# A change to a kernel

A Trainium2 kernel in raw Bass. Each change is traced through the code before it is run; then its result is given, and at the end why.

## The inputs

From the reference program:

~~~python
kernel_name = 'mk_decoder_postln_d1_seqx_r8_95b9ea'
~~~

The reference program's inputs, by name, type and shape:

~~~text
x: float32 [16, 56, 256]
ctx_2048: float32 [16, 1500, 256]
mask_BxS2_ik0: int32 [16, 1500]
L0_attn_Wq: float32 [256, 256]
L0_attn_bq: float32 [256]
L0_attn_Wk: float32 [256, 128]
L0_attn_bk: float32 [128]
L0_attn_Wv: float32 [256, 128]
L0_attn_bv: float32 [128]
L0_attn_Wo: float32 [256, 256]
L0_attn_bo: float32 [256]
L0_attn_Wr: float32 [256, 16]
L0_attn_br: float32 [16]
L0_xattn_Wq: float32 [256, 256]
L0_xattn_bq: float32 [256]
L0_xattn_Wk: float32 [256, 256]
L0_xattn_bk: float32 [256]
L0_xattn_Wv: float32 [256, 256]
L0_xattn_bv: float32 [256]
L0_xattn_Wo: float32 [256, 256]
L0_xattn_bo: float32 [256]
L0_xattn_ln_gamma: float32 [256]
L0_xattn_ln_beta: float32 [256]
L0_xattn_residual_scale: float32 []
L0_ffn_weight_up: float32 [1024, 256]
L0_ffn_weight_down: float32 [256, 1024]
L0_ffn_norm_weight: float32 [256]
L0_ffn_gamma: float32 [256]
~~~

## The kernel

This version passes the check below. Parts that the changes do not touch are left out, as marked.

~~~python
from contextlib import ExitStack
import numpy as np
import concourse.bass as bass
from concourse import mybir
F32 = mybir.dt.float32
F32R = mybir.dt.float32r
BF16 = mybir.dt.bfloat16
I32 = mybir.dt.int32
ALU = mybir.AluOpType
ACT = mybir.ActivationFunctionType
AX = mybir.AxisListType
B, SEQ, D = 16, 56, 256
CTX = 1500
NH, HD = 16, 16
NKV = 8
HID = 1024
TOPK = SEQ // 2
TILES = B // 2
SLOT = 64
KD = D // 128
CT = 125
NT = CTX // CT
NCH = 3
CH = CTX // NCH
TPC = NT // NCH
QUAD = 4 * SEQ
HQ = 2 * QUAD
SCALE = float(HD) ** -0.5
CLIP = 50.0
EXP_MAX = float(np.exp(np.float64(CLIP)))
EXP_MIN = float(np.exp(np.float64(-CLIP)))
NEG = -1e30
MAGIC = 1.5 * 2.0 ** 23
QB = 127.0
R_BQK, R_BO1, R_BO2, R_LNG, R_LNB, R_NW, R_FG = 0, 384, 640, 896, 1152, 1408, 1664
R_ALL = 1920
C_BV1, C_BQ2, C_BK2, C_BV2, C_BR, C_RS = 0, 2, 6, 8, 10, 11
C_ALL = 12
K_ID, K_D8, K_D4, K_DJ, K_DH, K_COS, K_SIN = 0, 128, 136, 140, 142, 158, 174
K_ALL = 190
LAG = 4
def spread(ap, axis, n):
    ap = ap.unsqueeze(axis)
    shape = list(ap.shape)
    shape[axis] = n
    return ap.to_broadcast(shape)
def build(nc, x, xT, ctxT, mask, w_qk, w_v, w_r, w_o, w_q2, w_k2, w_v2, w_o2, w_up, w_down,
          rows, cols, consts, out):
    with ExitStack() as ctx:
        def sb(name, shape, dt=F32):
            return ctx.enter_context(nc.sbuf_tensor(name, shape, dt))
        def sem(name):
            return ctx.enter_context(nc.semaphore(name))
        SC = ctx.enter_context(nc.psum_tensor("SC", [128, 2, 2, 512], F32))
        ACC = ctx.enter_context(nc.psum_tensor("ACC", [128, 2, 512], F32))
        W0 = ctx.enter_context(nc.psum_tensor("W0", [128, 512], F32))
        W1 = ctx.enter_context(nc.psum_tensor("W1", [128, 512], F32))
        W = [W0, W1]
        kc = sb("kc", [128, K_ALL])
        ident = kc[:, K_ID:K_ID + 128]
        d8 = kc[:, K_D8:K_D8 + 8]
        d4 = kc[:, K_D4:K_D4 + 4]
        dj = kc[:, K_DJ:K_DJ + 2]
        dh = kc[:, K_DH:K_DH + 16]
        rc = sb("rc", [128, R_ALL])
        cc = sb("cc", [128, C_ALL])
        ident_b = sb("ident_b", [128, 128], BF16)
        ones = sb("ones", [128, 64])
        ones_b = sb("ones_b", [64, 64], BF16)
        half = sb("half", [128, 1])
        mark = sb("mark", [1, 2])
        pbuf = sb("pbuf", [128, 4 * 2 * HQ])
        wqk, wv, wr, wo, wq2 = (
            pbuf[:, KD * o:KD * (o + n)].rearrange("p (k n) -> p k n", k=KD)
            for o, n in ((0, 384), (384, 128), (512, 32), (544, D), (800, 512)))
# ... lines 76 to 86 left out
        nbr = sb("nbr", [128, 1])
# ... lines 88 to 90 left out
        x1_all = sb("x1_all", [128, TILES, D])
        q2_all = sb("q2_all", [128, TILES, 4, 128])
# ... lines 93 to 96 left out
        kst = [sb(f"kst{i}", [128, 4, CTX], F32R) for i in range(2)]
# ... lines 98 to 103 left out
        raw = [v2[i][:, :, :].rearrange("p a n -> p (a n)") for i in range(2)]
        at = [0]
        def cut(n):
            i, o = at[0] // (NT * D), at[0] % (NT * D)
            if o + n > NT * D:
                i, o = i + 1, 0
            at[0] = i * NT * D + o + n
            return raw[i][:, o:o + n]
        xTt = cut(KD * 128).rearrange("p (k n) -> p k n", k=KD)
        xt = cut(D)
        xb = cut(D)
        qk = cut(384)
        rcos = cut(384)
        qkr = cut(384)
        er = cut(64)
        sg = [cut(SEQ + 4) for _ in range(3)]
        m8 = cut(8)
        qT = cut(256).rearrange("p (j n) -> p j n", j=2)
        pe = cut(2 * NKV * SLOT)
        pe4 = pe.rearrange("p (g j k) -> p g j k", g=NKV, j=2)[:, :, :, 0:SEQ]
        pe3 = pe.rearrange("p (h k) -> p h k", k=SLOT)[:, :, 0:SEQ]
        st_max = cut(16)
        st_sum = cut(16)
        st_rec = cut(16)
        oT = cut(256).rearrange("p (j n) -> p j n", j=2)
        y1 = cut(D)
        stats = cut(6)
        aggr = cut(2)
        veps = cut(1)
        rstd = cut(1)
        x1T = cut(256).rearrange("p (j n) -> p j n", j=2)
# ... lines 135 to 148 left out
        kbd = sb("kbd", [128, 2, NKV * SEQ])
        pT = sb("pT", [128, NKV, 128])
        vbd = sb("vbd", [128, 2, NKV, 32])
        negm = sb("negm", [64, SEQ], BF16)
        drop = sb("drop", [64, NH, SEQ], BF16)
# ... lines 154 to 167 left out
        x_in = sem("x_in")
        xT_in = sem("xT_in")
# ... lines 170 to 182 left out
        qk_ready = sem("qk_ready")
        rv_ready = sem("rv_ready")
        qk_biased = sem("qk_biased")
        er_ready = sem("er_ready")
        vbd_ready = sem("vbd_ready")
        rope_cos = sem("rope_cos")
        rope_sin = sem("rope_sin")
        roped = sem("roped")
        qT_ready = sem("qT_ready")
        kT_ready = sem("kT_ready")
        qT_copied = sem("qT_copied")
        kbd_ready = sem("kbd_ready")
        sig_plus = sem("sig_plus")
        sig_ready = sem("sig_ready")
        top8 = sem("top8")
        top8_out = sem("top8_out")
        negm_ready = sem("negm_ready")
        drop_ready = sem("drop_ready")
        s1_ready = sem("s1_ready")
        s1_max = sem("s1_max")
        s1_sub = sem("s1_sub")
        p1_exp = sem("p1_exp")
        p1_sum = sem("p1_sum")
        p1_rec = sem("p1_rec")
        p1_norm = sem("p1_norm")
        pT_ready = sem("pT_ready")
        pT_copied = sem("pT_copied")
        oT_ready = sem("oT_ready")
        oT_copied = sem("oT_copied")
        o1_ready = sem("o1_ready")
        xb_ready = sem("xb_ready")
        y1_ready = sem("y1_ready")
        y1_stats = sem("y1_stats")
        y1_aggr = sem("y1_aggr")
        y1_veps = sem("y1_veps")
        y1_rstd = sem("y1_rstd")
        x1_ready = sem("x1_ready")
        x1T_ready = sem("x1T_ready")
        x1T_copied = sem("x1T_copied")
        q2_ready = sem("q2_ready")
        q2_copied = sem("q2_copied")
# ... lines 224 to 263 left out
        def _(sp):
# ... lines 265 to 282 left out
            def load_context(b, c, slot):
                sp.dma_start(craw[:, slot, :, :],
                             ctxT[bass.ds(b, 1), :, c * CH:(c + 1) * CH].rearrange(
                                 "o (k p) n -> p (o k) n", p=128)).then_inc(c_in[c], 16)
# ... lines 287 to 290 left out
            sp.dma_start(xTt, xT[:, 0:128].rearrange("(k p) n -> p k n", p=128)).then_inc(xT_in, 16)
            sp.dma_start(xt, x[0, :, :]).then_inc(x_in, 16)
            with sp.Fori(1, TILES) as t:
                sp.wait_ge(rv_ready, t)
                sp.dma_start(xTt, xT[:, bass.ds(t * 128, 128)].rearrange(
                    "(k p) n -> p k n", p=128)).then_inc(xT_in, 16)
                sp.wait_ge(xb_ready, t)
                sp.dma_start(xt, x[bass.ds(t, 1), :, :].rearrange("o p n -> p (o n)")).then_inc(x_in, 16)
            def next_chunks(b, par, first=0):
                for c in range(first, NCH):
                    sp.wait_ge(clo_ready, b * NCH + (c - 1))
                    load_context(b, c, (par * NCH + c) % 2)
# ... lines 303 to 314 left out
        def _(te):
            te.wait_ge(set_ones, 3)
            te.wait_ge(wq_abs, 2)
            te.matmul(W0[0:64, 0:2], ones[:, :], wsum[:, :], start=True, stop=True).then_inc(den_ready, 1)
            te.matmul(W0[64:128, 0:2], ones[:, :], wsum[:, :], start=True, stop=True).then_inc(wq_sum, 1)
            te.wait_ge(wq_mean, 1)
            def stage1(t):
                te.wait_ge(xT_in, t * 16 + 16)
                for k in range(KD):
                    mm = te.matmul(W0[:, 0:384], xTt[:, k, :], wqk[:, k, :], start=k == 0, stop=k == KD - 1)
                mm.then_inc(qk_ready, 1)
                for b in range(2):
                    for k in range(KD):
                        te.matmul(W1[32 * b:32 * b + 32, 0:SLOT], wr[:, k, :],
                                  xTt[:, k, SLOT * b:SLOT * b + SLOT], start=k == 0, stop=k == KD - 1)
                for b in range(2):
                    for k in range(KD):
                        for j in range(2):
                            mm = te.matmul(W1[SLOT * j:SLOT * j + SLOT, 128 + 128 * b:256 + 128 * b],
                                           xTt[:, k, SLOT * b:SLOT * b + SLOT],
                                           wv[:, k, :], start=k == 0, stop=k == KD - 1)
                mm.then_inc(rv_ready, 1)
                te.wait_ge(roped, t + 1)
                for j in range(2):
                    mm = te.transpose(W0[:, 128 * j:128 * j + 128], qkr[:, 128 * j:128 * j + 128], ident)
                mm.then_inc(qT_ready, 1)
                te.wait_ge(er_ready, t + 1)
                te.wait_ge(vbd_ready, t * 2 + 2)
                te.transpose(W1[:, 0:128], qkr[:, 256:384], ident).then_inc(kT_ready, 1)
                te.wait_ge(qT_copied, t + 1)
                te.wait_ge(kbd_ready, t * 2 + 2)
                te.wait_ge(drop_ready, t + 1)
                for j in range(2):
                    for b in range(2):
                        o = W[j][SLOT * b:SLOT * b + SLOT, 0:NKV * SEQ]
                        te.matmul(o, qT[:, j, SLOT * b:SLOT * b + SLOT], kbd[:, b, :], start=True, stop=False)
                        mm = te.matmul(o, ones_b[32 * b:32 * b + 32, :],
                                       drop[32 * b:32 * b + 32, NKV * j:NKV * j + NKV, :],
                                       start=False, stop=True)
                    mm.then_inc(s1_ready, 1)
                te.wait_ge(s1_sub, t * 2 + 2)
                te.wait_ge(p1_norm, t + 1)
                for g in range(NKV):
                    mm = te.transpose(W[g // 4][:, 128 * (g % 4):128 * (g % 4) + 128],
                                      pe[:, 128 * g:128 * g + 128], ident)
                    if g % 4 == 3:
                        mm.then_inc(pT_ready, 1)
                te.wait_ge(pT_copied, t * 2 + 2)
                for g in range(NKV):
                    for b in range(2):
                        c = 128 * (g // 4) + SLOT * b
                        mm = te.matmul(W0[32 * (g % 4):32 * (g % 4) + 32, c:c + SLOT], vbd[:, b, g, :],
                                       pT[:, g, SLOT * b:SLOT * b + SLOT], start=True, stop=True)
                mm.then_inc(oT_ready, 1)
                te.wait_ge(oT_copied, t * 2 + 2)
                for k in range(KD):
                    mm = te.matmul(W1[:, 0:D], oT[:, k, :], wo[:, k, :], start=k == 0, stop=k == KD - 1)
                mm.then_inc(o1_ready, 1)
                te.wait_ge(x1_ready, t * 2 + 2)
                for j in range(KD):
                    mm = te.transpose(W0[:, 128 * j:128 * j + 128], y1[:, 128 * j:128 * j + 128], ident)
                mm.then_inc(x1T_ready, 1)
                te.wait_ge(x1T_copied, t + 1)
                for q in range(4):
                    for k in range(KD):
                        mm = te.matmul(W1[:, 128 * q:128 * q + 128], wq2[:, k, 128 * q:128 * q + 128],
                                       x1T[:, k, :], start=k == 0, stop=k == KD - 1)
                mm.then_inc(q2_ready, 1)
                te.wait_ge(q2_copied, t * 4 + 4)
            te.wait_ge(wself_in, 96)
            te.wait_ge(const_in, 64)
            with te.Fori(0, TILES) as t:
                stage1(t)
# ... lines 388 to 514 left out
        def _(se):
            def stage1(t):
                se.wait_ge(rv_ready, t + 1)
                se.activation(er[0:64, :], W1[0:64, 0:SLOT], ACT.Exp, bias=nbr[0:64, :], scale=-1.0)\
                  .then_inc(er_ready, 1)
                se.wait_ge(qT_ready, t + 1)
                se.copy(qT.rearrange("p j n -> p (j n)"), W0[:, 0:256]).then_inc(qT_copied, 1)
                se.wait_ge(s1_sub, t * 2 + 2)
                se.activation(pe3, pe3, ACT.Exp, scale=SCALE).then_inc(p1_exp, 1)
                se.wait_ge(pT_ready, t * 2 + 2)
                se.copy(pT[:, 0:4, :].rearrange("p g n -> p (g n)"), W0[:, :]).then_inc(pT_copied, 1)
                se.wait_ge(oT_ready, t + 1)
                for j in range(2):
                    se.activation(oT[:, j, :], W0[:, 128 * j:128 * j + 128], ACT.Identity,
                                  bias=cc[:, C_BV1 + j:C_BV1 + j + 1]).then_inc(oT_copied, 1)
                se.wait_ge(x1T_ready, t + 1)
                se.copy(x1T.rearrange("p j n -> p (j n)"), W0[:, 0:256]).then_inc(x1T_copied, 1)
                se.wait_ge(q2_ready, t + 1)
                for q in range(4):
                    se.activation(q2_all[:, bass.ds(t, 1), q, :].rearrange("p o n -> p (o n)"),
                                  W1[:, 128 * q:128 * q + 128], ACT.Identity,
                                  bias=cc[:, C_BQ2 + q:C_BQ2 + q + 1]).then_inc(q2_copied, 1)
            se.wait_ge(set_cols, 2)
            with se.Fori(0, TILES) as t:
                stage1(t)
# ... lines 540 to 602 left out
        def _(ge):
            ge.memset(ones[:, :], 1.0).then_inc(set_ones, 1)
            ge.memset(ones_b[:, :], 1.0).then_inc(set_ones, 1)
            ge.memset(half[:, :], -0.5).then_inc(set_ones, 1)
            ge.wait_ge(set_ones, 3)
            with ge.Fori(0, TILES) as t:
                ge.wait_ge(negm_ready, t + 1)
                ge.tensor_tensor(drop[:, :, :], spread(negm[:, :], 1, NH), spread(dh[0:64, :], 2, SEQ),
                                 ALU.mult).then_inc(drop_ready, 1)
                ge.wait_ge(y1_veps, t + 1)
                ge.tensor_tensor(rstd, veps, half[:, :], ALU.pow).then_inc(y1_rstd, 1)
            def split_low(m, par, c):
                ge.wait_ge(chi_ready, m * NCH + (c + 1))
                ge.tensor_tensor(clo[:, c, :, :], craw[:, (par * NCH + c) % 2, :, :], chi[:, c, :, :].bitcast(F32), ALU.subtract)\
                  .then_inc(clo_ready, 1)
# ... lines 618 to 648 left out
        def _(ve):
# ... lines 650 to 682 left out
            def wait_apart(semaphore, value):
                ve.wait_ge(semaphore, value)
                ve.tensor_copy(mark[:, 1:2], mark[:, 0:1])
            def stage1(t):
                ve.wait_ge(qk_ready, t + 1)
                ve.tensor_tensor(qk, W0[:, 0:384], rc[:, R_BQK:R_BQK + 384], ALU.add).then_inc(qk_biased, 1)
                ve.wait_ge(qk_biased, t + 1)
                heads = "p (h d) -> p h d"
                q3, c3, r3 = (a.rearrange(heads, d=HD) for a in (qk, rcos, qkr))
                cos = kc[:, K_COS:K_COS + HD]
                ve.tensor_tensor(c3, q3, spread(cos, 1, 24), ALU.mult).then_inc(rope_cos, 1)
                for h in range(2):
                    o, i = (slice(0, 8), slice(8, 16))[::1 - 2 * h]
                    ve.tensor_tensor(r3[:, :, o], q3[:, :, i],
                                     spread(kc[:, K_SIN + o.start:K_SIN + o.stop], 1, 24), ALU.mult)\
                      .then_inc(rope_sin, 1)
                ve.wait_ge(rope_cos, t + 1)
                ve.wait_ge(rope_sin, t * 2 + 2)
                ve.tensor_tensor(qkr, qkr, rcos, ALU.add).then_inc(roped, 1)
                ve.wait_ge(er_ready, t + 1)
                for b in range(2):
                    ve.tensor_tensor(
                        vbd[:, b, :, :].rearrange("p g (j d) -> p g j d", j=2),
                        spread(W1[:, 128 + 128 * b:256 + 128 * b].rearrange(
                            "p (g d) -> p g d", d=HD), 2, 2),
                        spread(spread(dj, 2, HD), 1, NKV), ALU.mult).then_inc(vbd_ready, 1)
                ve.tensor_scalar(er[0:64, :], er[0:64, :], 1.0, None, ALU.add).then_inc(sig_plus, 1)
                ve.wait_ge(sig_plus, t + 1)
                ve.reciprocal(sg[0][0:64, 0:SEQ], er[0:64, 0:SEQ]).then_inc(sig_ready, 1)
                wait_apart(sig_ready, t + 1)
                cur = 0
                for r in range(4):
                    nxt = 1 + r % 2
                    ve.max(m8[0:64, :], sg[cur][0:64, :]).then_inc(top8, 1)
                    wait_apart(top8, t * 4 + (r + 1))
                    ve.match_replace(sg[nxt][0:64, :], m8[0:64, :], sg[cur][0:64, :], -1.0)\
                      .then_inc(top8_out, 1)
                    wait_apart(top8_out, t * 4 + (r + 1))
                    cur = nxt
                ve.tensor_scalar(negm[:, :], sg[cur][0:64, 0:SEQ], 0.0, NEG, ALU.is_ge, ALU.mult)\
                  .then_inc(negm_ready, 1)
                ve.wait_ge(x_in, t * 16 + 16)
                ve.tensor_tensor(xb, xt, rc[:, R_BO1:R_BO1 + D], ALU.add).then_inc(xb_ready, 1)
                ve.wait_ge(kT_ready, t + 1)
                for b in range(2):
                    ve.tensor_tensor(kbd[:, b, :].rearrange("p (g k) -> p g k", g=NKV),
                                     spread(W1[:, SLOT * b:SLOT * b + SEQ], 1, NKV),
                                     spread(d8, 2, SEQ), ALU.mult).then_inc(kbd_ready, 1)
                for j in range(2):
                    ve.wait_ge(s1_ready, t * 2 + (j + 1))
                    s3 = W[j][:, 0:NKV * SEQ].rearrange("p (g k) -> p g k", g=NKV)
                    ve.tensor_reduce(st_max[:, 8 * j:8 * j + 8], s3, AX.X, ALU.max).then_inc(s1_max, 1)
                    ve.wait_ge(s1_max, t * 2 + (j + 1))
                    ve.tensor_tensor(pe4[:, :, j, :], s3, spread(st_max[:, 8 * j:8 * j + 8], 2, SEQ),
                                     ALU.subtract).then_inc(s1_sub, 1)
                ve.wait_ge(p1_exp, t + 1)
                ve.tensor_reduce(st_sum, pe3, AX.X, ALU.add).then_inc(p1_sum, 1)
                ve.wait_ge(p1_sum, t + 1)
                ve.reciprocal(st_rec, st_sum).then_inc(p1_rec, 1)
                ve.wait_ge(p1_rec, t + 1)
                ve.tensor_tensor(pe3, pe3, spread(st_rec, 2, SEQ), ALU.mult).then_inc(p1_norm, 1)
                ve.wait_ge(pT_ready, t * 2 + 2)
                ve.tensor_copy(pT[:, 4:8, :].rearrange("p g n -> p (g n)"), W1[:, :])\
                  .then_inc(pT_copied, 1)
                ve.wait_ge(o1_ready, t + 1)
                ve.tensor_tensor(y1, W1[:, 0:D], xb, ALU.add).then_inc(y1_ready, 1)
                ve.wait_ge(y1_ready, t + 1)
                ve.bn_stats(stats, y1).then_inc(y1_stats, 1)
                wait_apart(y1_stats, t + 1)
                ve.bn_aggr(aggr, stats).then_inc(y1_aggr, 1)
                ve.wait_ge(y1_aggr, t + 1)
                ve.tensor_scalar(veps, aggr[:, 1:2], 1e-5, None, ALU.add).then_inc(y1_veps, 1)
                ve.wait_ge(y1_rstd, t + 1)
                ve.tensor_scalar(y1, y1, aggr[:, 0:1], rstd, ALU.subtract, ALU.mult).then_inc(x1_ready, 1)
                ve.wait_ge(x1_ready, t * 2 + 1)
                ve.tensor_copy(x1_all[:, bass.ds(t, 1), :].rearrange("p o n -> p (o n)"), y1)\
                  .then_inc(x1_ready, 1)
            ve.wait_ge(wq_done, 2)
            ve.memset(pe, 0.0)
            ve.memset(sg[0][0:64, SEQ:SEQ + 4], 2.0)
            with ve.Fori(0, TILES) as t:
                stage1(t)
            def split_high(m, par, c):
                ve.wait_ge(c_in[c], m * 16 + 16)
                ve.tensor_copy(chi[:, c, :, :], craw[:, (par * NCH + c) % 2, :, :]).then_inc(chi_ready, 1)
# ... lines 768 to 795 left out
            def only_own(o, src):
                return ve.tensor_tensor(o.rearrange(h4, a=2, h=4), src, spread(spread(d4, 2, SEQ), 1, 2), ALU.mult)
# ... lines 798 to 911 left out
def kernel(**inputs):
# ... lines 913 to 942 left out
    heads = np.concatenate([np.arange(j, NH, 2) for j in range(2)])
# ... lines 944 to 946 left out
    for b in range(2):
        r = slice(SLOT * b, SLOT * b + SEQ)
        consts[r, K_COS:K_COS + HD] = np.tile(np.cos(freqs), 2)
# ... lines 950 to 971 left out
    for name, v in arrays.items():
        v = np.ascontiguousarray(v)
        feeds[f"in_{name}"] = v
        args.append(nc.dram_tensor(f"in_{name}", v.shape, mybir.dt.from_np(v.dtype), kind="ExternalInput").ap())
    out = nc.dram_tensor("out", (B, SEQ, D), F32, kind="ExternalOutput").ap()
# ... lines 977 to 980 left out
~~~

## The check

Each version is built for the chip and then run in the instruction-level simulator with its race detector on. The run must end, and the outputs must be finite and agree with the reference within bounds. A version can fail by a data race, a semaphore race, a deadlock, NaN or inf, wrong values, a read of memory that it has not written, or a refusal by the build. The simulator fills memory that was never written with NaN and refuses most reads of bytes that still belong to an earlier tile. The race detector takes semaphore waits and drains, with what follows from them, as order. Queue order serves between TensorE's matmuls and transposes, except in the row-tile case below; on another engine it does not order a compute instruction's write after an earlier compute instruction's read, whatever the distance. It also counts as data races, when nothing orders them, two engines on one PSUM bank and 32-partition quadrant, reads included; two matmuls from different row tiles of one tiling mode into one bank and quadrant; and two Pool instructions in which different Q7 cores both read or both write the same 16 partitions, the cores being counted from each operand's start partition. A wait on an engine's compute instruction covers its earlier compute instructions. Most reads of SBUF or PSUM bytes last written under another tensor's name are refused, padding included.

## Change 1, to the kernel above

~~~diff
--- before.py
+++ after.py
@@ -94,6 +94,8 @@
         craw = sb("craw", [128, 2, KD, CH])
         chi = sb("chi", [128, NCH, KD, CH], F32R)
         clo = sb("clo", [128, NCH, KD, CH], F32R)
+        with ExitStack() as lent:
+            early = lent.enter_context(nc.sbuf_tensor("early", [128, 2 * 4 * CTX], F32))
         kst = [sb(f"kst{i}", [128, 4, CTX], F32R) for i in range(2)]
         v2 = [sb(f"v2_{i}", [128, NT, D]) for i in range(2)]
         p2 = [pbuf[0:CT, 2 * HQ * i:2 * HQ * i + 2 * HQ] for i in range(3)]
@@ -101,6 +103,9 @@
         qh = sb("qh", [128, 4, SEQ], F32R)
         ql = sb("ql", [128, 4, SEQ], F32R)
         qbd = [[sb(f"qbd{i}{k}", [128, 4, 4, SEQ], F32R) for k in range(2)] for i in range(2)]
+        kbd = sb("kbd", [128, 2, NKV * SEQ])
+        pT = sb("pT", [128, NKV, 128])
+        vbd = sb("vbd", [128, 2, NKV, 32])
         raw = [v2[i][:, :, :].rearrange("p a n -> p (a n)") for i in range(2)]
         at = [0]
         def cut(n):
@@ -109,29 +114,47 @@
                 i, o = i + 1, 0
             at[0] = i * NT * D + o + n
             return raw[i][:, o:o + n]
-        xTt = cut(KD * 128).rearrange("p (k n) -> p k n", k=KD)
-        xt = cut(D)
-        xb = cut(D)
-        qk = cut(384)
-        rcos = cut(384)
-        qkr = cut(384)
-        er = cut(64)
-        sg = [cut(SEQ + 4) for _ in range(3)]
-        m8 = cut(8)
-        qT = cut(256).rearrange("p (j n) -> p j n", j=2)
-        pe = cut(2 * NKV * SLOT)
-        pe4 = pe.rearrange("p (g j k) -> p g j k", g=NKV, j=2)[:, :, :, 0:SEQ]
-        pe3 = pe.rearrange("p (h k) -> p h k", k=SLOT)[:, :, 0:SEQ]
-        st_max = cut(16)
-        st_sum = cut(16)
-        st_rec = cut(16)
-        oT = cut(256).rearrange("p (j n) -> p j n", j=2)
-        y1 = cut(D)
-        stats = cut(6)
-        aggr = cut(2)
-        veps = cut(1)
-        rstd = cut(1)
-        x1T = cut(256).rearrange("p (j n) -> p j n", j=2)
+        early_at = [0]
+        def cut_early(n):
+            early_at[0] += n
+            assert early_at[0] <= 8 * CTX
+            return early[:, early_at[0] - n:early_at[0]]
+        class Tile:
+            pass
+        T1 = [Tile(), Tile()]
+        for u, cut1 in enumerate((cut, cut_early)):
+            m = T1[u]
+            m.W = (W0, W1) if u == 0 else (SC[:, 0, 0, :], SC[:, 0, 1, :])
+            m.xTt = cut1(KD * 128).rearrange("p (k n) -> p k n", k=KD)
+            m.xt = cut1(D)
+            m.xb = cut1(D)
+            m.qk = cut1(384)
+            m.rcos = cut1(384)
+            m.qkr = cut1(384)
+            m.er = cut1(64)
+            m.sg = [cut1(SEQ + 4) for _ in range(3)]
+            m.m8 = cut1(8)
+            m.qT = cut1(256).rearrange("p (j n) -> p j n", j=2)
+            m.pe = cut1(2 * NKV * SLOT)
+            m.pe4 = m.pe.rearrange("p (g j k) -> p g j k", g=NKV, j=2)[:, :, :, 0:SEQ]
+            m.pe3 = m.pe.rearrange("p (h k) -> p h k", k=SLOT)[:, :, 0:SEQ]
+            m.st_max = cut1(16)
+            m.st_sum = cut1(16)
+            m.st_rec = cut1(16)
+            m.oT = cut1(256).rearrange("p (j n) -> p j n", j=2)
+            m.y1 = cut1(D)
+            m.stats = cut1(6)
+            m.aggr = cut1(2)
+            m.veps = cut1(1)
+            m.rstd = cut1(1)
+            m.x1T = cut1(256).rearrange("p (j n) -> p j n", j=2)
+        T1[0].kbd, T1[0].pT, T1[0].vbd = kbd, pT, vbd
+        T1[1].kbd = cut_early(2 * NKV * SEQ).rearrange("p (b n) -> p b n", b=2)
+        T1[1].pT = cut_early(NKV * 128).rearrange("p (g n) -> p g n", g=NKV)
+        T1[1].vbd = cut_early(2 * NKV * 32).rearrange("p (b g n) -> p b g n", b=2, g=NKV)
+        for u in range(2):
+            T1[u].negm = sb(f"negm{u}", [64, SEQ], BF16)
+            T1[u].drop = cut_early(NH * SEQ // 2)[0:64, :].bitcast(BF16).rearrange("p (h k) -> p h k", h=NH)
         at[0] = 0
         oTb = cut(KD * 128).rearrange("p (j n) -> p j n", j=KD)
         x1c = cut(D)
@@ -146,11 +169,6 @@
         y3 = cut(D)
         stats3 = cut(6)
         small = cut(16)
-        kbd = sb("kbd", [128, 2, NKV * SEQ])
-        pT = sb("pT", [128, NKV, 128])
-        vbd = sb("vbd", [128, 2, NKV, 32])
-        negm = sb("negm", [64, SEQ], BF16)
-        drop = sb("drop", [64, NH, SEQ], BF16)
         hT_hi = kst[0][:, 0, 0:HID].rearrange("p (k n) -> p k n", k=8)
         hT_lo = kst[0][:, 1, 0:HID].rearrange("p (k n) -> p k n", k=8)
         up_raw, down_raw = (raw[i][:, 0:2 * HID] for i in range(2))
@@ -165,8 +183,8 @@
         wv_in = sem("wv_in")
         wup_in = sem("wup_in")
         wdn_in = sem("wdn_in")
-        x_in = sem("x_in")
-        xT_in = sem("xT_in")
+        x_in = [sem(f"x_in{u}") for u in range(2)]
+        xT_in = [sem(f"xT_in{u}") for u in range(2)]
         c_in = [sem(f"c_in{c}") for c in range(NCH)]
         y_out = sem("y_out")
         set_ones = sem("set_ones")
@@ -206,7 +224,8 @@
         p1_rec = sem("p1_rec")
         p1_norm = sem("p1_norm")
         pT_ready = sem("pT_ready")
-        pT_copied = sem("pT_copied")
+        pTa_copied = sem("pTa_copied")
+        pTb_copied = sem("pTb_copied")
         oT_ready = sem("oT_ready")
         oT_copied = sem("oT_copied")
         o1_ready = sem("o1_ready")
@@ -288,14 +307,19 @@
                 load_context(0, c, c)
             sp.wait_ge(wkv_split, 4)
             sp.wait_ge(wq_done, 2)
-            sp.dma_start(xTt, xT[:, 0:128].rearrange("(k p) n -> p k n", p=128)).then_inc(xT_in, 16)
-            sp.dma_start(xt, x[0, :, :]).then_inc(x_in, 16)
-            with sp.Fori(1, TILES) as t:
-                sp.wait_ge(rv_ready, t)
-                sp.dma_start(xTt, xT[:, bass.ds(t * 128, 128)].rearrange(
-                    "(k p) n -> p k n", p=128)).then_inc(xT_in, 16)
-                sp.wait_ge(xb_ready, t)
-                sp.dma_start(xt, x[bass.ds(t, 1), :, :].rearrange("o p n -> p (o n)")).then_inc(x_in, 16)
+            for u in range(2):
+                sp.dma_start(T1[u].xTt, xT[:, 128 * u:128 * u + 128].rearrange(
+                    "(k p) n -> p k n", p=128)).then_inc(xT_in[u], 16)
+                sp.dma_start(T1[u].xt, x[u, :, :]).then_inc(x_in[u], 16)
+            with sp.Fori(1, TILES // 2) as r:
+                for u in range(2):
+                    sp.wait_ge(rv_ready, r * 2 + (u - 1))
+                    sp.dma_start(T1[u].xTt, xT[:, bass.ds((r * 2 + u) * 128, 128)].rearrange(
+                        "(k p) n -> p k n", p=128)).then_inc(xT_in[u], 16)
+                for u in range(2):
+                    sp.wait_ge(xb_ready, r * 2 + (u - 1))
+                    sp.dma_start(T1[u].xt, x[bass.ds(r * 2 + u, 1), :, :].rearrange(
+                        "o p n -> p (o n)")).then_inc(x_in[u], 16)
             def next_chunks(b, par, first=0):
                 for c in range(first, NCH):
                     sp.wait_ge(clo_ready, b * NCH + (c - 1))
@@ -318,73 +342,86 @@
             te.matmul(W0[0:64, 0:2], ones[:, :], wsum[:, :], start=True, stop=True).then_inc(den_ready, 1)
             te.matmul(W0[64:128, 0:2], ones[:, :], wsum[:, :], start=True, stop=True).then_inc(wq_sum, 1)
             te.wait_ge(wq_mean, 1)
-            def stage1(t):
-                te.wait_ge(xT_in, t * 16 + 16)
-                for k in range(KD):
-                    mm = te.matmul(W0[:, 0:384], xTt[:, k, :], wqk[:, k, :], start=k == 0, stop=k == KD - 1)
-                mm.then_inc(qk_ready, 1)
-                for b in range(2):
+            def stage1(r, u, phase):
+                t, m = r * 2 + u, T1[u]
+                if phase == 0:
+                    te.wait_ge(xT_in[u], r * 16 + 16)
                     for k in range(KD):
-                        te.matmul(W1[32 * b:32 * b + 32, 0:SLOT], wr[:, k, :],
-                                  xTt[:, k, SLOT * b:SLOT * b + SLOT], start=k == 0, stop=k == KD - 1)
-                for b in range(2):
+                        mm = te.matmul(m.W[0][:, 0:384], m.xTt[:, k, :], wqk[:, k, :], start=k == 0, stop=k == KD - 1)
+                    mm.then_inc(qk_ready, 1)
+                    for b in range(2):
+                        for k in range(KD):
+                            te.matmul(m.W[1][32 * b:32 * b + 32, 0:SLOT], wr[:, k, :],
+                                      m.xTt[:, k, SLOT * b:SLOT * b + SLOT], start=k == 0, stop=k == KD - 1)
+                    for b in range(2):
+                        for k in range(KD):
+                            for j in range(2):
+                                mm = te.matmul(m.W[1][SLOT * j:SLOT * j + SLOT, 128 + 128 * b:256 + 128 * b],
+                                               m.xTt[:, k, SLOT * b:SLOT * b + SLOT],
+                                               wv[:, k, :], start=k == 0, stop=k == KD - 1)
+                    mm.then_inc(rv_ready, 1)
+                elif phase == 1:
+                    te.wait_ge(roped, t + 1)
+                    for j in range(2):
+                        mm = te.transpose(m.W[0][:, 128 * j:128 * j + 128], m.qkr[:, 128 * j:128 * j + 128], ident)
+                    mm.then_inc(qT_ready, 1)
+                    te.wait_ge(er_ready, t + 1)
+                    te.wait_ge(vbd_ready, t * 2 + 2)
+                    te.transpose(m.W[1][:, 0:128], m.qkr[:, 256:384], ident).then_inc(kT_ready, 1)
+                elif phase == 2:
+                    te.wait_ge(qT_copied, t + 1)
+                    te.wait_ge(kbd_ready, t * 2 + 2)
+                    te.wait_ge(drop_ready, t + 1)
+                    for j in range(2):
+                        for b in range(2):
+                            o = m.W[j][SLOT * b:SLOT * b + SLOT, 0:NKV * SEQ]
+                            te.matmul(o, m.qT[:, j, SLOT * b:SLOT * b + SLOT], m.kbd[:, b, :], start=True, stop=False)
+                            mm = te.matmul(o, ones_b[32 * b:32 * b + 32, :],
+                                           m.drop[32 * b:32 * b + 32, NKV * j:NKV * j + NKV, :],
+                                           start=False, stop=True)
+                        mm.then_inc(s1_ready, 1)
+                elif phase == 3:
+                    te.wait_ge(s1_sub, t * 2 + 2)
+                    te.wait_ge(p1_norm, t + 1)
+                    for g in range(NKV):
+                        mm = te.transpose(m.W[g // 4][:, 128 * (g % 4):128 * (g % 4) + 128],
+                                          m.pe[:, 128 * g:128 * g + 128], ident)
+                        if g % 4 == 3:
+                            mm.then_inc(pT_ready, 1)
+                elif phase == 4:
+                    te.wait_ge(pTa_copied, t + 1)
+                    te.wait_ge(pTb_copied, t + 1)
+                    for g in range(NKV):
+                        for b in range(2):
+                            c = 128 * (g // 4) + SLOT * b
+                            mm = te.matmul(m.W[0][32 * (g % 4):32 * (g % 4) + 32, c:c + SLOT], m.vbd[:, b, g, :],
+                                           m.pT[:, g, SLOT * b:SLOT * b + SLOT], start=True, stop=True)
+                    mm.then_inc(oT_ready, 1)
+                elif phase == 5:
+                    te.wait_ge(oT_copied, t * 2 + 2)
                     for k in range(KD):
-                        for j in range(2):
-                            mm = te.matmul(W1[SLOT * j:SLOT * j + SLOT, 128 + 128 * b:256 + 128 * b],
-                                           xTt[:, k, SLOT * b:SLOT * b + SLOT],
-                                           wv[:, k, :], start=k == 0, stop=k == KD - 1)
-                mm.then_inc(rv_ready, 1)
-                te.wait_ge(roped, t + 1)
-                for j in range(2):
-                    mm = te.transpose(W0[:, 128 * j:128 * j + 128], qkr[:, 128 * j:128 * j + 128], ident)
-                mm.then_inc(qT_ready, 1)
-                te.wait_ge(er_ready, t + 1)
-                te.wait_ge(vbd_ready, t * 2 + 2)
-                te.transpose(W1[:, 0:128], qkr[:, 256:384], ident).then_inc(kT_ready, 1)
-                te.wait_ge(qT_copied, t + 1)
-                te.wait_ge(kbd_ready, t * 2 + 2)
-                te.wait_ge(drop_ready, t + 1)
-                for j in range(2):
-                    for b in range(2):
-                        o = W[j][SLOT * b:SLOT * b + SLOT, 0:NKV * SEQ]
-                        te.matmul(o, qT[:, j, SLOT * b:SLOT * b + SLOT], kbd[:, b, :], start=True, stop=False)
-                        mm = te.matmul(o, ones_b[32 * b:32 * b + 32, :],
-                                       drop[32 * b:32 * b + 32, NKV * j:NKV * j + NKV, :],
-                                       start=False, stop=True)
-                    mm.then_inc(s1_ready, 1)
-                te.wait_ge(s1_sub, t * 2 + 2)
-                te.wait_ge(p1_norm, t + 1)
-                for g in range(NKV):
-                    mm = te.transpose(W[g // 4][:, 128 * (g % 4):128 * (g % 4) + 128],
-                                      pe[:, 128 * g:128 * g + 128], ident)
-                    if g % 4 == 3:
-                        mm.then_inc(pT_ready, 1)
-                te.wait_ge(pT_copied, t * 2 + 2)
-                for g in range(NKV):
-                    for b in range(2):
-                        c = 128 * (g // 4) + SLOT * b
-                        mm = te.matmul(W0[32 * (g % 4):32 * (g % 4) + 32, c:c + SLOT], vbd[:, b, g, :],
-                                       pT[:, g, SLOT * b:SLOT * b + SLOT], start=True, stop=True)
-                mm.then_inc(oT_ready, 1)
-                te.wait_ge(oT_copied, t * 2 + 2)
-                for k in range(KD):
-                    mm = te.matmul(W1[:, 0:D], oT[:, k, :], wo[:, k, :], start=k == 0, stop=k == KD - 1)
-                mm.then_inc(o1_ready, 1)
-                te.wait_ge(x1_ready, t * 2 + 2)
-                for j in range(KD):
-                    mm = te.transpose(W0[:, 128 * j:128 * j + 128], y1[:, 128 * j:128 * j + 128], ident)
-                mm.then_inc(x1T_ready, 1)
-                te.wait_ge(x1T_copied, t + 1)
-                for q in range(4):
-                    for k in range(KD):
-                        mm = te.matmul(W1[:, 128 * q:128 * q + 128], wq2[:, k, 128 * q:128 * q + 128],
-                                       x1T[:, k, :], start=k == 0, stop=k == KD - 1)
-                mm.then_inc(q2_ready, 1)
-                te.wait_ge(q2_copied, t * 4 + 4)
+                        mm = te.matmul(m.W[1][:, 0:D], m.oT[:, k, :], wo[:, k, :], start=k == 0, stop=k == KD - 1)
+                    mm.then_inc(o1_ready, 1)
+                elif phase == 6:
+                    te.wait_ge(x1_ready, t * 2 + 2)
+                    for j in range(KD):
+                        mm = te.transpose(m.W[0][:, 128 * j:128 * j + 128], m.y1[:, 128 * j:128 * j + 128], ident)
+                    mm.then_inc(x1T_ready, 1)
+                elif phase == 7:
+                    te.wait_ge(x1T_copied, t + 1)
+                    for q in range(4):
+                        for k in range(KD):
+                            mm = te.matmul(m.W[1][:, 128 * q:128 * q + 128], wq2[:, k, 128 * q:128 * q + 128],
+                                           m.x1T[:, k, :], start=k == 0, stop=k == KD - 1)
+                    mm.then_inc(q2_ready, 1)
+                elif phase == 8:
+                    te.wait_ge(q2_copied, t * 4 + 4)
             te.wait_ge(wself_in, 96)
             te.wait_ge(const_in, 64)
-            with te.Fori(0, TILES) as t:
-                stage1(t)
+            with te.Fori(0, TILES // 2) as r:
+                for phase in range(9):
+                    for u in range(2):
+                        stage1(r, u, phase)
             three = ((0, 0), (0, 1), (1, 0))
             cparts = (chi, clo)
             def kv_piece(m, k, prev=False):
@@ -513,30 +550,40 @@
                 mm.then_inc(dn_ready, 1)
         @block.scalar
         def _(se):
-            def stage1(t):
-                se.wait_ge(rv_ready, t + 1)
-                se.activation(er[0:64, :], W1[0:64, 0:SLOT], ACT.Exp, bias=nbr[0:64, :], scale=-1.0)\
-                  .then_inc(er_ready, 1)
-                se.wait_ge(qT_ready, t + 1)
-                se.copy(qT.rearrange("p j n -> p (j n)"), W0[:, 0:256]).then_inc(qT_copied, 1)
-                se.wait_ge(s1_sub, t * 2 + 2)
-                se.activation(pe3, pe3, ACT.Exp, scale=SCALE).then_inc(p1_exp, 1)
-                se.wait_ge(pT_ready, t * 2 + 2)
-                se.copy(pT[:, 0:4, :].rearrange("p g n -> p (g n)"), W0[:, :]).then_inc(pT_copied, 1)
-                se.wait_ge(oT_ready, t + 1)
-                for j in range(2):
-                    se.activation(oT[:, j, :], W0[:, 128 * j:128 * j + 128], ACT.Identity,
-                                  bias=cc[:, C_BV1 + j:C_BV1 + j + 1]).then_inc(oT_copied, 1)
-                se.wait_ge(x1T_ready, t + 1)
-                se.copy(x1T.rearrange("p j n -> p (j n)"), W0[:, 0:256]).then_inc(x1T_copied, 1)
-                se.wait_ge(q2_ready, t + 1)
-                for q in range(4):
-                    se.activation(q2_all[:, bass.ds(t, 1), q, :].rearrange("p o n -> p (o n)"),
-                                  W1[:, 128 * q:128 * q + 128], ACT.Identity,
-                                  bias=cc[:, C_BQ2 + q:C_BQ2 + q + 1]).then_inc(q2_copied, 1)
+            def stage1(r, u, phase):
+                t, m = r * 2 + u, T1[u]
+                if phase == 0:
+                    se.wait_ge(rv_ready, t + 1)
+                    se.activation(m.er[0:64, :], m.W[1][0:64, 0:SLOT], ACT.Exp, bias=nbr[0:64, :], scale=-1.0)\
+                      .then_inc(er_ready, 1)
+                elif phase == 1:
+                    se.wait_ge(qT_ready, t + 1)
+                    se.copy(m.qT.rearrange("p j n -> p (j n)"), m.W[0][:, 0:256]).then_inc(qT_copied, 1)
+                elif phase == 2:
+                    se.wait_ge(s1_sub, t * 2 + 2)
+                    se.activation(m.pe3, m.pe3, ACT.Exp, scale=SCALE).then_inc(p1_exp, 1)
+                elif phase == 3:
+                    se.wait_ge(pT_ready, t * 2 + 2)
+                    se.copy(m.pT[:, 0:4, :].rearrange("p g n -> p (g n)"), m.W[0][:, :]).then_inc(pTa_copied, 1)
+                elif phase == 4:
+                    se.wait_ge(oT_ready, t + 1)
+                    for j in range(2):
+                        se.activation(m.oT[:, j, :], m.W[0][:, 128 * j:128 * j + 128], ACT.Identity,
+                                      bias=cc[:, C_BV1 + j:C_BV1 + j + 1]).then_inc(oT_copied, 1)
+                elif phase == 5:
+                    se.wait_ge(x1T_ready, t + 1)
+                    se.copy(m.x1T.rearrange("p j n -> p (j n)"), m.W[0][:, 0:256]).then_inc(x1T_copied, 1)
+                elif phase == 6:
+                    se.wait_ge(q2_ready, t + 1)
+                    for q in range(4):
+                        se.activation(q2_all[:, bass.ds(t, 1), q, :].rearrange("p o n -> p (o n)"),
+                                      m.W[1][:, 128 * q:128 * q + 128], ACT.Identity,
+                                      bias=cc[:, C_BQ2 + q:C_BQ2 + q + 1]).then_inc(q2_copied, 1)
             se.wait_ge(set_cols, 2)
-            with se.Fori(0, TILES) as t:
-                stage1(t)
+            with se.Fori(0, TILES // 2) as r:
+                for phase in range(7):
+                    for u in range(2):
+                        stage1(r, u, phase)
             def evacuate(m, par, k, item0, item1):
                 c, r = k // TPC, k % TPC
                 if r < 2:
@@ -605,12 +652,14 @@
             ge.memset(ones_b[:, :], 1.0).then_inc(set_ones, 1)
             ge.memset(half[:, :], -0.5).then_inc(set_ones, 1)
             ge.wait_ge(set_ones, 3)
-            with ge.Fori(0, TILES) as t:
-                ge.wait_ge(negm_ready, t + 1)
-                ge.tensor_tensor(drop[:, :, :], spread(negm[:, :], 1, NH), spread(dh[0:64, :], 2, SEQ),
-                                 ALU.mult).then_inc(drop_ready, 1)
-                ge.wait_ge(y1_veps, t + 1)
-                ge.tensor_tensor(rstd, veps, half[:, :], ALU.pow).then_inc(y1_rstd, 1)
+            with ge.Fori(0, TILES // 2) as r:
+                for u in range(2):
+                    ge.wait_ge(negm_ready, r * 2 + (u + 1))
+                    ge.tensor_tensor(T1[u].drop, spread(T1[u].negm[:, :], 1, NH),
+                                     spread(dh[0:64, :], 2, SEQ), ALU.mult).then_inc(drop_ready, 1)
+                for u in range(2):
+                    ge.wait_ge(y1_veps, r * 2 + (u + 1))
+                    ge.tensor_tensor(T1[u].rstd, T1[u].veps, half[:, :], ALU.pow).then_inc(y1_rstd, 1)
             def split_low(m, par, c):
                 ge.wait_ge(chi_ready, m * NCH + (c + 1))
                 ge.tensor_tensor(clo[:, c, :, :], craw[:, (par * NCH + c) % 2, :, :], chi[:, c, :, :].bitcast(F32), ALU.subtract)\
@@ -683,85 +732,97 @@
             def wait_apart(semaphore, value):
                 ve.wait_ge(semaphore, value)
                 ve.tensor_copy(mark[:, 1:2], mark[:, 0:1])
-            def stage1(t):
-                ve.wait_ge(qk_ready, t + 1)
-                ve.tensor_tensor(qk, W0[:, 0:384], rc[:, R_BQK:R_BQK + 384], ALU.add).then_inc(qk_biased, 1)
-                ve.wait_ge(qk_biased, t + 1)
-                heads = "p (h d) -> p h d"
-                q3, c3, r3 = (a.rearrange(heads, d=HD) for a in (qk, rcos, qkr))
-                cos = kc[:, K_COS:K_COS + HD]
-                ve.tensor_tensor(c3, q3, spread(cos, 1, 24), ALU.mult).then_inc(rope_cos, 1)
-                for h in range(2):
-                    o, i = (slice(0, 8), slice(8, 16))[::1 - 2 * h]
-                    ve.tensor_tensor(r3[:, :, o], q3[:, :, i],
-                                     spread(kc[:, K_SIN + o.start:K_SIN + o.stop], 1, 24), ALU.mult)\
-                      .then_inc(rope_sin, 1)
-                ve.wait_ge(rope_cos, t + 1)
-                ve.wait_ge(rope_sin, t * 2 + 2)
-                ve.tensor_tensor(qkr, qkr, rcos, ALU.add).then_inc(roped, 1)
-                ve.wait_ge(er_ready, t + 1)
-                for b in range(2):
-                    ve.tensor_tensor(
-                        vbd[:, b, :, :].rearrange("p g (j d) -> p g j d", j=2),
-                        spread(W1[:, 128 + 128 * b:256 + 128 * b].rearrange(
-                            "p (g d) -> p g d", d=HD), 2, 2),
-                        spread(spread(dj, 2, HD), 1, NKV), ALU.mult).then_inc(vbd_ready, 1)
-                ve.tensor_scalar(er[0:64, :], er[0:64, :], 1.0, None, ALU.add).then_inc(sig_plus, 1)
-                ve.wait_ge(sig_plus, t + 1)
-                ve.reciprocal(sg[0][0:64, 0:SEQ], er[0:64, 0:SEQ]).then_inc(sig_ready, 1)
-                wait_apart(sig_ready, t + 1)
-                cur = 0
-                for r in range(4):
-                    nxt = 1 + r % 2
-                    ve.max(m8[0:64, :], sg[cur][0:64, :]).then_inc(top8, 1)
-                    wait_apart(top8, t * 4 + (r + 1))
-                    ve.match_replace(sg[nxt][0:64, :], m8[0:64, :], sg[cur][0:64, :], -1.0)\
-                      .then_inc(top8_out, 1)
-                    wait_apart(top8_out, t * 4 + (r + 1))
-                    cur = nxt
-                ve.tensor_scalar(negm[:, :], sg[cur][0:64, 0:SEQ], 0.0, NEG, ALU.is_ge, ALU.mult)\
-                  .then_inc(negm_ready, 1)
-                ve.wait_ge(x_in, t * 16 + 16)
-                ve.tensor_tensor(xb, xt, rc[:, R_BO1:R_BO1 + D], ALU.add).then_inc(xb_ready, 1)
-                ve.wait_ge(kT_ready, t + 1)
-                for b in range(2):
-                    ve.tensor_tensor(kbd[:, b, :].rearrange("p (g k) -> p g k", g=NKV),
-                                     spread(W1[:, SLOT * b:SLOT * b + SEQ], 1, NKV),
-                                     spread(d8, 2, SEQ), ALU.mult).then_inc(kbd_ready, 1)
-                for j in range(2):
-                    ve.wait_ge(s1_ready, t * 2 + (j + 1))
-                    s3 = W[j][:, 0:NKV * SEQ].rearrange("p (g k) -> p g k", g=NKV)
-                    ve.tensor_reduce(st_max[:, 8 * j:8 * j + 8], s3, AX.X, ALU.max).then_inc(s1_max, 1)
-                    ve.wait_ge(s1_max, t * 2 + (j + 1))
-                    ve.tensor_tensor(pe4[:, :, j, :], s3, spread(st_max[:, 8 * j:8 * j + 8], 2, SEQ),
-                                     ALU.subtract).then_inc(s1_sub, 1)
-                ve.wait_ge(p1_exp, t + 1)
-                ve.tensor_reduce(st_sum, pe3, AX.X, ALU.add).then_inc(p1_sum, 1)
-                ve.wait_ge(p1_sum, t + 1)
-                ve.reciprocal(st_rec, st_sum).then_inc(p1_rec, 1)
-                ve.wait_ge(p1_rec, t + 1)
-                ve.tensor_tensor(pe3, pe3, spread(st_rec, 2, SEQ), ALU.mult).then_inc(p1_norm, 1)
-                ve.wait_ge(pT_ready, t * 2 + 2)
-                ve.tensor_copy(pT[:, 4:8, :].rearrange("p g n -> p (g n)"), W1[:, :])\
-                  .then_inc(pT_copied, 1)
-                ve.wait_ge(o1_ready, t + 1)
-                ve.tensor_tensor(y1, W1[:, 0:D], xb, ALU.add).then_inc(y1_ready, 1)
-                ve.wait_ge(y1_ready, t + 1)
-                ve.bn_stats(stats, y1).then_inc(y1_stats, 1)
-                wait_apart(y1_stats, t + 1)
-                ve.bn_aggr(aggr, stats).then_inc(y1_aggr, 1)
-                ve.wait_ge(y1_aggr, t + 1)
-                ve.tensor_scalar(veps, aggr[:, 1:2], 1e-5, None, ALU.add).then_inc(y1_veps, 1)
-                ve.wait_ge(y1_rstd, t + 1)
-                ve.tensor_scalar(y1, y1, aggr[:, 0:1], rstd, ALU.subtract, ALU.mult).then_inc(x1_ready, 1)
-                ve.wait_ge(x1_ready, t * 2 + 1)
-                ve.tensor_copy(x1_all[:, bass.ds(t, 1), :].rearrange("p o n -> p (o n)"), y1)\
-                  .then_inc(x1_ready, 1)
+            def stage1(r, u, phase):
+                t, m = r * 2 + u, T1[u]
+                if phase == 0:
+                    ve.wait_ge(qk_ready, t + 1)
+                    ve.tensor_tensor(m.qk, m.W[0][:, 0:384], rc[:, R_BQK:R_BQK + 384], ALU.add).then_inc(qk_biased, 1)
+                    ve.wait_ge(qk_biased, t + 1)
+                    heads = "p (h d) -> p h d"
+                    q3, c3, r3 = (a.rearrange(heads, d=HD) for a in (m.qk, m.rcos, m.qkr))
+                    cos = kc[:, K_COS:K_COS + HD]
+                    ve.tensor_tensor(c3, q3, spread(cos, 1, 24), ALU.mult).then_inc(rope_cos, 1)
+                    for h in range(2):
+                        o, i = (slice(0, 8), slice(8, 16))[::1 - 2 * h]
+                        ve.tensor_tensor(r3[:, :, o], q3[:, :, i],
+                                         spread(kc[:, K_SIN + o.start:K_SIN + o.stop], 1, 24), ALU.mult)\
+                          .then_inc(rope_sin, 1)
+                    ve.wait_ge(rope_cos, t + 1)
+                    ve.wait_ge(rope_sin, t * 2 + 2)
+                    ve.tensor_tensor(m.qkr, m.qkr, m.rcos, ALU.add).then_inc(roped, 1)
+                    ve.wait_ge(er_ready, t + 1)
+                    for b in range(2):
+                        ve.tensor_tensor(
+                            m.vbd[:, b, :, :].rearrange("p g (j d) -> p g j d", j=2),
+                            spread(m.W[1][:, 128 + 128 * b:256 + 128 * b].rearrange(
+                                "p (g d) -> p g d", d=HD), 2, 2),
+                            spread(spread(dj, 2, HD), 1, NKV), ALU.mult).then_inc(vbd_ready, 1)
+                elif phase == 1:
+                    ve.tensor_scalar(m.er[0:64, :], m.er[0:64, :], 1.0, None, ALU.add).then_inc(sig_plus, 1)
+                    ve.wait_ge(sig_plus, t + 1)
+                    ve.reciprocal(m.sg[0][0:64, 0:SEQ], m.er[0:64, 0:SEQ]).then_inc(sig_ready, 1)
+                    wait_apart(sig_ready, t + 1)
+                    cur = 0
+                    for k in range(4):
+                        nxt = 1 + k % 2
+                        ve.max(m.m8[0:64, :], m.sg[cur][0:64, :]).then_inc(top8, 1)
+                        wait_apart(top8, t * 4 + (k + 1))
+                        ve.match_replace(m.sg[nxt][0:64, :], m.m8[0:64, :], m.sg[cur][0:64, :], -1.0)\
+                          .then_inc(top8_out, 1)
+                        wait_apart(top8_out, t * 4 + (k + 1))
+                        cur = nxt
+                    ve.tensor_scalar(m.negm[:, :], m.sg[cur][0:64, 0:SEQ], 0.0, NEG, ALU.is_ge, ALU.mult)\
+                      .then_inc(negm_ready, 1)
+                elif phase == 2:
+                    ve.wait_ge(x_in[u], r * 16 + 16)
+                    ve.tensor_tensor(m.xb, m.xt, rc[:, R_BO1:R_BO1 + D], ALU.add).then_inc(xb_ready, 1)
+                    ve.wait_ge(kT_ready, t + 1)
+                    for b in range(2):
+                        ve.tensor_tensor(m.kbd[:, b, :].rearrange("p (g k) -> p g k", g=NKV),
+                                         spread(m.W[1][:, SLOT * b:SLOT * b + SEQ], 1, NKV),
+                                         spread(d8, 2, SEQ), ALU.mult).then_inc(kbd_ready, 1)
+                elif phase == 3:
+                    for j in range(2):
+                        ve.wait_ge(s1_ready, t * 2 + (j + 1))
+                        s3 = m.W[j][:, 0:NKV * SEQ].rearrange("p (g k) -> p g k", g=NKV)
+                        ve.tensor_reduce(m.st_max[:, 8 * j:8 * j + 8], s3, AX.X, ALU.max).then_inc(s1_max, 1)
+                        ve.wait_ge(s1_max, t * 2 + (j + 1))
+                        ve.tensor_tensor(m.pe4[:, :, j, :], s3, spread(m.st_max[:, 8 * j:8 * j + 8], 2, SEQ),
+                                         ALU.subtract).then_inc(s1_sub, 1)
+                elif phase == 4:
+                    ve.wait_ge(p1_exp, t + 1)
+                    ve.tensor_reduce(m.st_sum, m.pe3, AX.X, ALU.add).then_inc(p1_sum, 1)
+                    ve.wait_ge(p1_sum, t + 1)
+                    ve.reciprocal(m.st_rec, m.st_sum).then_inc(p1_rec, 1)
+                    ve.wait_ge(p1_rec, t + 1)
+                    ve.tensor_tensor(m.pe3, m.pe3, spread(m.st_rec, 2, SEQ), ALU.mult).then_inc(p1_norm, 1)
+                elif phase == 5:
+                    ve.wait_ge(pT_ready, t * 2 + 2)
+                    ve.tensor_copy(m.pT[:, 4:8, :].rearrange("p g n -> p (g n)"), m.W[1][:, :])\
+                      .then_inc(pTb_copied, 1)
+                elif phase == 6:
+                    ve.wait_ge(o1_ready, t + 1)
+                    ve.tensor_tensor(m.y1, m.W[1][:, 0:D], m.xb, ALU.add).then_inc(y1_ready, 1)
+                    ve.wait_ge(y1_ready, t + 1)
+                    ve.bn_stats(m.stats, m.y1).then_inc(y1_stats, 1)
+                    wait_apart(y1_stats, t + 1)
+                    ve.bn_aggr(m.aggr, m.stats).then_inc(y1_aggr, 1)
+                    ve.wait_ge(y1_aggr, t + 1)
+                    ve.tensor_scalar(m.veps, m.aggr[:, 1:2], 1e-5, None, ALU.add).then_inc(y1_veps, 1)
+                elif phase == 7:
+                    ve.wait_ge(y1_rstd, t + 1)
+                    ve.tensor_scalar(m.y1, m.y1, m.aggr[:, 0:1], m.rstd, ALU.subtract, ALU.mult).then_inc(x1_ready, 1)
+                    ve.wait_ge(x1_ready, t * 2 + 1)
+                    ve.tensor_copy(x1_all[:, bass.ds(t, 1), :].rearrange("p o n -> p (o n)"), m.y1)\
+                      .then_inc(x1_ready, 1)
             ve.wait_ge(wq_done, 2)
-            ve.memset(pe, 0.0)
-            ve.memset(sg[0][0:64, SEQ:SEQ + 4], 2.0)
-            with ve.Fori(0, TILES) as t:
-                stage1(t)
+            for m in T1:
+                ve.memset(m.pe, 0.0)
+                ve.memset(m.sg[0][0:64, SEQ:SEQ + 4], 2.0)
+            with ve.Fori(0, TILES // 2) as r:
+                for phase in range(8):
+                    for u in range(2):
+                        stage1(r, u, phase)
             def split_high(m, par, c):
                 ve.wait_ge(c_in[c], m * 16 + 16)
                 ve.tensor_copy(chi[:, c, :, :], craw[:, (par * NCH + c) % 2, :, :]).then_inc(chi_ready, 1)
~~~

### Trace

1. The diff in order.
 - `early`, [128, 12000] F32, is allocated in an inner stack that closes before `kst` is allocated.
 - `kbd`, `pT`, `vbd` move up; their shapes are unchanged.
 - `T1[0]` keeps the `cut` buffers in `raw` and the banks `W0`, `W1`. `T1[1]` takes the same set from `early`, with `SC[:, 0, 0, :]` and `SC[:, 0, 1, :]`.
 - `negm` becomes two tensors; both `drop` buffers are BF16 views of `early`.
 - `x_in`, `xT_in` become one semaphore per `u`; `pT_copied` becomes `pTa_copied` and `pTb_copied`.
 - SP, TensorE, ScalarE, Pool and VectorE loop over 4 rounds of two tiles, `t = r * 2 + u`, split in phases.

2. Size of `early`. xTt, xt, xb: 768. qk, rcos, qkr: 1920. er: 1984. sg 3 × 60: 2164. m8: 2172. qT: 2428. pe: 3452. three st: 3500. oT: 3756. y1: 4012. stats, aggr, veps, rstd: 4022. x1T: 4278. kbd 896: 5174. pT 1024: 6198. vbd 512: 6710. two drops of 448: 7606. The assert's limit is 12000. `early` takes 48000 bytes per partition, equal to two `kst` of 4·1500·4 = 24000. SBUF need falls by `drop` (1792 bytes) and grows by one `negm` (112), so the total does not rise.

3. Are the views well formed? `drop`: 448 fp32 words are 896 bf16, and NH·SEQ = 16·56 = 896, so the rearrange fits. The slice is contiguous per partition and starts on 4 bytes. `vbd` 2·8·32 = 512 and `kbd` 2·448 = 896 fit. `m.W[1][0:64, 0:SLOT]` indexes a 2-D view of one 2 KiB bank. Every new operand starts at partition 0 or as before, so VectorE's two SBUF inputs stay in one quadrant, and Pool reads and writes only SBUF, both drops starting at partition 0. Legal.

4. Do the phases deadlock? Round 0:
 - TensorE phase 0 runs both tiles after `xT_in[u]` 16. ScalarE phase 0 gives er_ready 1, 2. VectorE phase 0 gives roped 1, 2 and vbd_ready 2, 4.
 - TensorE phase 1 needs just those. ScalarE phase 1 copies qT. VectorE phase 1 gives negm_ready 1, 2; Pool gives drop_ready 1, 2. VectorE phase 2 gives kbd_ready 2, 4.
 - TensorE phase 2 follows, VectorE phase 3 gives s1_sub 2, 4, ScalarE phase 2 the exponentials, VectorE phase 4 p1_norm 1, 2.
 - TensorE phase 3, then ScalarE 3 and VectorE 5, then TensorE 4, ScalarE 4, TensorE 5.
 - VectorE phase 6 makes both veps, Pool both rstd, VectorE 7 both x1; TensorE 6, ScalarE 5, TensorE 7, ScalarE 6, TensorE 8.
 Pool does two drops and then two pows, the same order as VectorE's phases 1 and 6. No cycle appears.

5. Counts. In round 1 (t = 2, 3) `x1_ready` stands at 4; VectorE waits `t * 2 + 1` = 5, then 7; TensorE waits 6, 8. In round 3, t = 7: top8 waits 29 to 32, q2_copied 32, pT_ready 16, s1_max 16. Each matches four rounds of two tiles. VectorE's inner loop is now named `k`, so it does not overwrite the round `r`.

6. Can different increments meet one wait? ScalarE and VectorE both used to increment `pT_copied`. With two tiles in flight ScalarE's two could count for tile 0 while VectorE's was missing. The split gives each semaphore one engine, and phase 4 waits `t + 1` on both. All other stage-one semaphores have one incrementing engine. For the DMAs, per-`u` semaphores keep one transfer in flight each: the next `x_in[u]` is issued after `xb_ready`, whose producer waited for the previous one. The Trainium skill's DMA page asks for one semaphore per in-flight slot, and this has it.

7. SP indices. r = 1, u = 0 loads tile 2 after rv_ready ≥ 1, meaning tile 0's last read of its `xTt`; u = 1 waits 2. r = 3, u = 1 waits 6, tile 5 being the previous owner. `xb_ready` has the same form. x_in waits 16, 32, 48, 64. SP's r = 2 load needs rv_ready 3, reached in TensorE's round 1 with loads already issued. Closed.

8. PSUM within a tile. The Trainium skill's PSUM page makes any two engines on one bank and quadrant a collision, reads included.
 - W[0]: qk read by VectorE, closed by `roped`; qT copy by `qT_copied`; scores by `s1_sub`; pT by `pTa_copied`; oT by `oT_copied`; x1T by `x1T_copied`.
 - W[1]: er and v closed by er_ready, vbd_ready; kT by `kbd_ready`; scores by `s1_sub`; pT by `pTb_copied`; y1 by `x1_ready`; q2 by phase 8.
 The two tiles use four different banks, so a read of `W1` beside a write of `SC` is no conflict. The drop matmul with start=False follows its own start=True matmul in the same bank with no foreign matmul between them.

9. Writes after reads across rounds. `pe`: TensorE's transposes, then `pT_ready` on VectorE in phase 5. `kbd`: `s1_ready`. `vbd` and the upper `pT`: `o1_ready`. The lower `pT`: `oT_ready`. `oT`: `x1T_ready`. `x1T`: `q2_ready`. `y1`: VectorE's own copy to `x1_all` is behind TensorE's `x1_ready` wait, and `qk_ready` of the next round brings that back. `st_max`: `p1_exp`. `st_rec`: `pT_ready`. `rcos`: `kT_ready`. `veps`: `y1_rstd`. `drop`: VectorE increments the next `negm_ready` only after `s1_ready`. `negm`: the same `s1_ready` follows TensorE's drop_ready wait. `m8`: `wait_apart(top8_out, ...)`. All closed.

10. First reads of `early`. `ve.memset(m.pe, 0.0)` now runs for both tiles, so the padding columns that the transposes read hold zero under the name `early`. The sg tail of 2.0 is written for both before `sig_ready`. xTt and xt come by DMA; qk, rcos, qkr and vbd are written in full. Reads of drop are on partitions 0 to 63, all written. No unwritten byte is read.

11. Does `early` collide with `kst`, its likely address-mate? Later `kst` writes lie in left-out code (evacuate and others). If they evacuate projections, they follow TensorE work after phase 8, whose wait q2_copied 32 carries x1_ready 16 and with it VectorE, Pool, ScalarE and both DMA streams. Later kst reads would then find bytes rewritten under kst's name. A setup use or once-only fill of `kst` is not shown, nor is the setup's use of `SC`; both stay unguessed. Use of a handle after its stack closes rests on the allocator only reusing the address, which nothing printed contradicts.

12. Same question for `SC` at the far end: stage two may write it from TensorE only after phase 8, when ScalarE's last reads are counted and VectorE's are behind x1_ready. Closed from the printed side.

13. Weighing. No fault was found in counts, banks, buffers or phase order. The riskiest new access is tile 1's scratch in `early` over `kst`; `te.wait_ge(q2_copied, t * 4 + 4)` at t = 7, with x1_ready before it, closes it for TensorE-fed writers. Remaining doubt is the unprinted use of kst and the build's acceptance of the lent tensor and of the narrowing bitcast. The forecast is a pass.

Verdict before the run: it passes the check (chance of passing: 80 in 100).

### Result

The version passed the check.

## Why change 1 passed

A near version failed with a semaphore race:

~~~text
SemaphoreRace: DVE (I-3267) increments semaphore 151:pT_copied from 2 to 3 and is not ordered after PE (I-320)'s wait for it >= 2, which can be met by Activation (I-1943) (incremented it to 2) and also by this update: on hardware the wait may pass after either.
~~~

From that version to this one:

~~~diff
--- before.py
+++ after.py
@@ -225,5 +225,6 @@
         p1_norm = sem("p1_norm")
         pT_ready = sem("pT_ready")
-        pT_copied = sem("pT_copied")
+        pTa_copied = sem("pTa_copied")
+        pTb_copied = sem("pTb_copied")
         oT_ready = sem("oT_ready")
         oT_copied = sem("oT_copied")
@@ -389,5 +390,6 @@
                             mm.then_inc(pT_ready, 1)
                 elif phase == 4:
-                    te.wait_ge(pT_copied, t * 2 + 2)
+                    te.wait_ge(pTa_copied, t + 1)
+                    te.wait_ge(pTb_copied, t + 1)
                     for g in range(NKV):
                         for b in range(2):
@@ -563,5 +565,5 @@
                 elif phase == 3:
                     se.wait_ge(pT_ready, t * 2 + 2)
-                    se.copy(m.pT[:, 0:4, :].rearrange("p g n -> p (g n)"), m.W[0][:, :]).then_inc(pT_copied, 1)
+                    se.copy(m.pT[:, 0:4, :].rearrange("p g n -> p (g n)"), m.W[0][:, :]).then_inc(pTa_copied, 1)
                 elif phase == 4:
                     se.wait_ge(oT_ready, t + 1)
@@ -798,5 +800,5 @@
                     ve.wait_ge(pT_ready, t * 2 + 2)
                     ve.tensor_copy(m.pT[:, 4:8, :].rearrange("p g n -> p (g n)"), m.W[1][:, :])\
-                      .then_inc(pT_copied, 1)
+                      .then_inc(pTb_copied, 1)
                 elif phase == 6:
                     ve.wait_ge(o1_ready, t + 1)
~~~

The easiest place to break was the hand-over of `pT`. It has two writers: ScalarE copies `m.pT[:, 0:4, :]` from `m.W[0]`, VectorE copies `m.pT[:, 4:8, :]` from `m.W[1]`. With two tiles in flight, both queues can move on to tile 1 without TensorE having passed its tile-0 wait.

In the near version both incremented `pT_copied`, and TensorE waited for `t * 2 + 2`. For tile 0 that is 2, which ScalarE's copies for tiles 0 and 1 could supply while VectorE's tile-0 copy was missing. The message shows this kind of mix: the wait for >= 2 "can be met by Activation (I-1943)" and also by DVE (I-3267), whose increment from 2 to 3 is not ordered after that wait.

In this version `pTa_copied` is incremented by ScalarE alone and `pTb_copied` by VectorE alone. TensorE's phase 4 waits for `t + 1` on each, so a later tile's copy on one engine cannot stand in for the other engine's. The deciding rule, that different unordered increments must not be able to meet one wait, comes from the message. In the kernel before the change, one tile ran at a time: `te.wait_ge(pT_copied, t * 2 + 2)` came before any transpose of the next tile, so the shared count was safe there.

On a chip. No chip run of this version is shown, and a pass in the simulator leaves that open.

The trace in hindsight. The forecast was right. Step 6 decided it: it named the shared `pT_copied`, the exact fault of the near version, and the line that removes it. Step 7 holds: with r = 3, u = 1 the load is for tile 7, tile 5 is the previous owner of that buffer, and waiting for 6 covers it; "r = 1, u = 0 loads tile 2 after rv_ready ≥ 1" agrees with `r * 2 + (u - 1)` = 1. Steps 11 and 12 rested on left-out uses of `kst` and `SC`; the pass settles them, and the lent tensor and its bitcast, for the build and the simulator only.

To carry over. When a one-tile loop is changed to keep two tiles in flight, check each semaphore that two engines increment: one engine's increments for the next tile must not be able to fill the count that a wait expects from the other engine.
